# A change to a kernel

A Trainium2 kernel in raw Bass. Each change is traced through the code before it is run; then its result is given, and at the end why.

## The inputs

From the reference program:

~~~python
kernel_name = 'mk_xattn_ffn_d1_seqx_r4_129f37'
~~~

The reference program's inputs, by name, type and shape:

~~~text
x: float32 [4, 512, 512]
ctx_1024: float32 [4, 512, 256]
L0_xattn_Wq: float32 [128, 256]
L0_xattn_bq: float32 [128]
L0_xattn_Wk: float32 [128, 256]
L0_xattn_bk: float32 [128]
L0_ffn_gate_cp: float32 [8134]
L0_ffn_up_cp: float32 [8134]
L0_ffn_down_cp: float32 [8134]
~~~

## The kernel

This version passes the check below. Parts that the changes do not touch are left out, as marked.

~~~python
import numpy as np
import concourse.bass as bass
from concourse import mybir
from contextlib import ExitStack
BF16 = mybir.dt.np(mybir.dt.bfloat16)
B, TOK, HID, CTX, DK, INTER = 4, 512, 512, 256, 128, 2048
NCTRL = int(INTER * HID / 128.9)
STEP = (NCTRL - 1) / (INTER * HID - 1)
PERIOD = 1 / STEP
P = 128
NT = HID // P
CLS = 4
MT = INTER // P
G_NODES = 4 * CLS + 1
G_FN = 2 * G_NODES
G_K = 3 * G_FN
# ... lines 17 to 19 left out
D_EDGES = (0, 32, 64, 94, 130, 164, 196, 227, 262, 292, 327, 355, 387, 421, 453, 485, 521, 552, 582, 617, 650, 685,
# ... lines 21 to 23 left out
D_CELLS = len(D_EDGES) - 1
D_NODES = len(D_EDGES)
D_LIVE = 64
# ... lines 27 to 34 stand in the diff
S2, S3 = 256.0, 2048.0
EPS = 1e-5
def hermite(u):
# ... lines 38 to 59 left out
    r2 = x**2 - (value * e**2 + slope * 2 * e * width * STEP)
    r3 = x**3 - (value * e**3 + slope * 3 * e**2 * width * STEP)
# ... lines 62 to 64 left out
    first = PERIOD * (1 - (start - np.floor(start)))
# ... lines 66 to 78 left out
    down = (np.searchsorted(D_EDGES, np.arange(INTER), side="right") - 1) % CLS
# ... lines 80 to 86 left out
def constants():
# ... lines 88 to 92 left out
    part = np.arange(G_K) // G_FN
# ... lines 94 to 98 left out
    jump = {2: np.array([0.5, -1, 0, 1, -0.5]), 3: np.array([0.5, -2, 3, -2, 0.5])}
    pick = np.zeros((2, 2, 2, 32, CLS, 2, P))
    r2, r3 = np.zeros((P, INTER)), np.zeros((P, INTER))
# ... lines 102 to 112 left out
        mid, half = (phase.max() + phase.min()) / 2, (phase.max() - phase.min()) / 2
# ... lines 114 to 137 left out
    basis, spread = np.zeros((P, MT, D_LIVE)), np.zeros((HALF, MT, P))
# ... lines 139 to 144 left out
    r2, r3 = np.zeros((P, MT, CLS, 2, BLK)), np.zeros((P, MT, CLS, 2, BLK))
    for m in range(MT):
# ... lines 147 to 152 left out
        spread[k, m, np.arange(P)] = 0.5 / S2
        both = np.stack(cell_residual(tiles[m][:, None], left[k][:, None], right[k][:, None], place[k]))
        both = both.reshape(2, P, CLS, CLS, BLK)
        r2[:, m], r3[:, m] = both[:, :, :, blocks(w)]
        both[:, :, :, blocks(w)] = 0
        if both.any():
# ... lines 159 to 165 stand in the diff
    f32, f32r, bf16, fp16 = mybir.dt.float32, mybir.dt.float32r, mybir.dt.bfloat16, mybir.dt.float16
    ALU, ACT, AX = mybir.AluOpType, mybir.ActivationFunctionType, mybir.AxisListType
    ctx = ExitStack()
    with ctx:
        def sb(name, shape, dt, stack=ctx):
            return stack.enter_context(nc.sbuf_tensor(name, shape, dt))
        def sem(name):
            return ctx.enter_context(nc.semaphore(name))
        wqk = sb("wqk", [P, 2, CTX // P, DK], f32)
# ... lines 175 to 183 left out
        gu_r = [sb(f"{n}_r", [P, CLS, CLS * P], f32r) for n in ("gate", "up")]
        gu_v = [sb(f"{n}_v", [G_K, MT, P], f32r) for n in ("gate", "up")]
        d_v = sb("d_v", [P, 2, HID], f32r)
        d_u = sb("d_u", [P, MT, 2, P], f32r)
        ctxT = sb("ctxT", [P, CTX // P, TOK], f32)
        qk = sb("qk", [P, 2, TOK], f32)
# ... lines 190 to 199 stand in the diff
        bst1, bst2 = sb("bst1", [P, NT, 6], f32), sb("bst2", [P, NT, 6], f32)
        mv1, mv2 = sb("mv1", [P, NT, 2], f32), sb("mv2", [P, NT, 2], f32)
# ... lines 202 to 210 stand in the diff
        basis_f = sb("basis_f", [P, MT, D_LIVE], f32, prep)
        coef = sb("coef", [2 * WROWS, 2, CLS, G_K], f32, prep)
        prod2 = sb("prod2", [P, 2, 2, HID], f32, prep)
        win = sb("win", [P, INTER], f32, prep)
# ... lines 215 to 229 stand in the diff
        inter = sb("inter", [P, 3, TOK], f32)
        il = sb("il", [P, 2, TOK], f32r)
        zd = sb("zd", [P, 2, TOK], f32r)
# ... lines 233 to 239 stand in the diff
            first, n = 2 * w, 16 if w + 1 < CLS else 15
            row = d_u[:, CLS * w:CLS * (w + 1), part]
            if w + 1 < CLS:
                return row.rearrange("p m (q e) -> p m q e", e=8)[:, :, :, first:first + 4]
            return row[:, :, first:first + 8 * n].rearrange("p m (q e) -> p m q e", e=8)[:, :, :, 0:4]
# ... lines 245 to 247 left out
        def in_tiles(psum):
            return psum[0:G_K, :].rearrange("p (w n) -> p w n", w=CLS)
        bank = [ctx.enter_context(nc.psum_tensor(f"bank{n}", [P, 512], f32)) for n in range(8)]
        gbank, ubank, obank = bank[0:2], bank[2:4], bank[0:4]
        zgbank, zdbank = bank[4], bank[5]
        abank = bank[6:8]
# ... lines 254 to 260 stand in the diff
            stats2 mv2_done ve2_done rstd2_done xn2_done xn2T_mm xn2r_done xn2l_done
            wqk_hi wqk_split basis_hi basis_split ctx_hi ctx_split qkl_done
            x1_kept zg_mm zg_hi zg_done g_mm u_mm silu_done mult_done ih_done il_done zd_mm zd_hi zd_done
            out_mm out_added"""
        s = {n: sem(n) for n in names.split()}
        def first(b):
            return isinstance(b, int) and b == 0
        def attention_only(st):
            st.constants()
            st.qk(0)
            for t in range(2):
                st.softmax(0, t)
                st.energy(0, t)
            for a in range(4):
                st.split_windows(a)
                st.powers(a)
# ... lines 277 to 287 stand in the diff
            st.residual(1)
            for t in range(2):
                st.prob_t(0, t)
            st.spread(3)
            st.residual(2)
# ... lines 293 to 315 left out
            st.residual(6)
            st.add_xm(0, 0)
            st.xm(0, 2)
            for u in range(6, 8):
                st.node_weights(u)
            st.residual(7)
# ... lines 322 to 356 stand in the diff
                st.split_ctx(a)
            st.activate(b, 0)
            st.activate(b, 1)
            st.round_inter(b, 0)
            if a is not None:
                st.qk(a)
# ... lines 363 to 466 left out
            if a is not None:
# ... lines 468 to 470 left out
                st.cast_t(a, 2)
            st.down(b, 3, range(MT))
            if a is not None:
                for t in range(2, 4):
                    st.norm_t(a, t)
                st.cast_t(a, 3)
# ... lines 477 to 483 stand in the diff
        @block.sync
        def _(sp):
            def load(dst, name, signal):
                sp.dma_start(dst, d[name]).then_inc(s[signal], 16)
            def load_window(n, name):
                rows = d[name].rearrange("(r q) n -> r (q n)", q=P // WROWS)
                sp.dma_start(win[WROWS * n:WROWS * (n + 1), :], rows).then_inc(s["win_in"], 16)
            load(wqk[:, 1], "wkT", "wqk_in")
            load(wqk[:, 0], "wqT", "wqk_in")
            sp.dma_start(ctxT[:], d["ctxT"][0]).then_inc(s["ctx_in"], 16)
# ... lines 494 to 501 left out
            load(r2g[:], "g_r2", "r_in")
            load(r3g[:], "g_r3", "r_in")
            load(power[:], "g_power", "power_in")
            load(coef[:].rearrange("p u a n -> p u (a n)"), "g_coef", "coef_in")
            load(g_low[:], "g_low", "coef_in")
            load(ident[:], "ident", "ident_in")
# ... lines 508 to 522 stand in the diff
            def fetch(src, b):
                return d[src][bass.ds(b, 1)].rearrange("a p t n -> (a p) t n")
            def batch(b, more):
                sp.wait_ge(s["xn2_done"], NT * (b + 1))
                sp.wait_ge(s["x1_kept"], b + 1)
                sp.dma_start(x[:], fetch("x", b + 1)).then_inc(s["x_in"], 16)
                sp.wait_ge(s["xn2T_mm"], NT * (b + 1))
                sp.dma_start(xT[:], fetch("xT", b + 1)).then_inc(s["xt_in"], 16)
                if more:
                    sp.wait_ge(s["ctx_split"], b + 1)
                    sp.dma_start(ctxT[:], fetch("ctxT", b + 2)).then_inc(s["ctx_in"], 16)
                for t in range(NT):
                    store(b, t)
            sp.wait_ge(s["qk_mm"], 2)
# ... lines 537 to 544 left out
        def _(act):
            class Stages:
# ... lines 547 to 552 left out
                def qk(b):
                    for n in range(2):
                        act.wait_ge(s["qk_mm"], 2 * b + n + 1)
# ... lines 556 to 558 left out
                        dst = qk if first(b) else qk_h
                        nc.scalar.activation(dst[:, n], abank[n][:], ACT.Identity, bias=bqk[:, n:n + 1]).then_inc(s["qk_done"], 1)
                def split_ctx(b):
                    act.wait_ge(s["ctx_in"], 16 * (b + 1))
                    act.wait_ge(s["xm_mm"], NT * b)
                    nc.scalar.activation(ctx_h, ctxT[:], ACT.Copy).then_inc(s["ctx_hi"], 1)
                def split_weights():
                    act.wait_ge(s["wqk_in"], 2 * 16)
                    nc.scalar.activation(wqk_h[:], wqk[:], ACT.Copy).then_inc(s["wqk_hi"], 1)
# ... lines 568 to 573 stand in the diff
                    pass
                def softmax(b, t):
# ... lines 576 to 581 stand in the diff
                    pass
                def scale(b):
                    pass
                def spread(r):
                    pass
                def residual(r):
                    pass
                def prob_t(b, t):
# ... lines 590 to 595 stand in the diff
                    if not (isinstance(b, int) and b == 0):
                        act.wait_ge(s["u_mm"], MT * b)
                    nc.scalar.activation(xh[:], xT[:], ACT.Copy).then_inc(s["xh_done"], 1)
                def powers(a):
                    pass
                def node_weights(u):
                    n, a = u // CLS, u % CLS
                    act.wait_ge(s["node_mm"], u + 1)
                    nc.scalar.activation(gu_v[n][:, a:MT:CLS], in_tiles(bank[4 + u % 2]), ACT.Copy).then_inc(s["node_hi"], 1)
                def down_nodes():
# ... lines 606 to 616 stand in the diff
                    act.wait_ge(s["du_zero"], 1)
                    for w in range(CLS):
                        nc.scalar.activation(live(0, w), live_basis(w), ACT.Copy).then_inc(s["du_hi"], 1)
                def xm(b, t):
                    pass
                def add_xm(b, t):
                    act.wait_ge(s["xm_mm"], NT * b + t + 1)
# ... lines 624 to 628 left out
                    nc.scalar.activation(xm_[:, t % 2], abank[t % 2][:], ACT.Identity, bias=nmr1[:, t:t + 1],
                                         scale=rstd1[:, t:t + 1]).then_inc(s["xm_scaled"], 1)
                def cast_t(b, t):
                    act.wait_ge(s["xn2T_mm"], NT * b + t + 1)
                    nc.scalar.activation(xn2r[:, t], abank[t % 2][:], ACT.Copy).then_inc(s["xn2r_done"], 1)
                def norm_t(b, t):
                    pass
# ... lines 636 to 642 stand in the diff
                def gate_up(b, m):
                    pass
                def activate(b, m):
                    act.wait_ge(s["g_mm"], MT * b + m + 1)
                    if m >= 3:
                        act.wait_ge(s["il_done"], MT * b + m - 2)
                    nc.scalar.activation(inter[:, m % 3], gbank[m % 2][:], ACT.Silu).then_inc(s["silu_done"], 1)
                def round_inter(b, m):
                    act.wait_ge(s["mult_done"], MT * b + m + 1)
                    nc.scalar.activation(ih[:, m], inter[:, m % 3], ACT.Copy).then_inc(s["ih_done"], 1)
                def down_basis(b, m):
                    pass
                def down_split(b):
                    act.wait_ge(s["zd_mm"], MT * (b + 1))
                    act.wait_ge(s["energy_mm"], NT * (b + 1) if isinstance(b, int) and b == B - 1 else NT * (b + 2))
                    nc.scalar.activation(zd[:, 0], zdbank[:], ACT.Copy).then_inc(s["zd_hi"], 1)
                def down(b, t, tiles):
                    pass
                def down_tail(b, t):
                    pass
# ... lines 663 to 665 left out
        def _(dve):
            V = nc.vector
            class Stages:
# ... lines 669 to 684 left out
                def split_ctx(b):
                    dve.wait_ge(s["ctx_hi"], b)
                    V.tensor_tensor(ctx_l, ctxT[:], ctx_h.bitcast(f32), ALU.subtract).then_inc(s["ctx_split"], 1)
                def split_weights():
                    dve.wait_ge(s["wqk_hi"], 1)
                    V.tensor_tensor(wqk_l[:], wqk[:], wqk_h[:].bitcast(f32), ALU.subtract).then_inc(s["wqk_split"], 1)
# ... lines 691 to 693 left out
                def stats(b):
# ... lines 695 to 700 left out
                    for t in range(NT):
                        last = V.bn_aggr(mv1[:, t], bst1[:, t])
                    last.then_inc(s["mv1_done"], 1)
                def mean_shift(b):
                    dve.wait_ge(s["rstd1_done"], b + 1)
                    V.scalar_tensor_tensor(nmr1[:], mv1[:, :, 0], -1.0, rstd1[:], ALU.mult, ALU.mult).then_inc(s["nmr_done"], 1)
                def energy(b, t):
                    pass
                def softmax(b, t):
                    dve.wait_ge(s["energy_mm"], NT * b + t + 1)
                    V.tensor_reduce(nmax[:, t:t + 1], abank[t % 2][:], AX.X, ALU.max, negate=True).then_inc(s["max_done"], 1)
                def scale(b):
                    dve.wait_ge(s["exp_done"], NT * (b + 1))
                    V.reciprocal(rinv[:], rsum[:]).then_inc(s["rinv_done"], 1)
                    dve.wait_ge(s["rinv_done"], b + 1)
                    for t in range(NT):
                        V.tensor_scalar(prob[:, t], prob[:, t], rinv[:, t:t + 1], None, ALU.mult).then_inc(s["prob_done"], 1)
                def spread(r):
                    pass
                def residual(r):
                    dve.wait_ge(s["res_mm"], r + 1)
                    if r == 0:
# ... lines 723 to 743 stand in the diff
                def node_weights(u):
                    n, a = u // CLS, u % CLS
                    if u == 0:
                        dve.wait_ge(s["coef_in"], 2 * 16)
                    dve.wait_ge(s["node_hi"], u + 1)
                    part = gu_v[n][:, a:MT:CLS]
                    V.scalar_tensor_tensor(part, part.bitcast(f32), g_low[:, 1:2], in_tiles(bank[4 + u % 2]), ALU.mult, ALU.add).then_inc(s["node_done"], 1)
                def down_nodes():
                    dve.wait_ge(s["dtap_mul"], 4)
                    V.tensor_tensor(d_coef[:, 0:2], d_coef[:, 0:2], d_coef[:, 2:4], ALU.add).then_inc(s["dtap_sum"], 1)
                    dve.wait_ge(s["dtap_sum"], 1)
                    V.tensor_tensor(d_coef[:, 0], d_coef[:, 0], d_coef[:, 1], ALU.add).then_inc(s["dtap_sum"], 1)
# ... lines 756 to 762 left out
                    V.scalar_tensor_tensor(ja, jb, 2.0, ja, ALU.mult, ALU.add).then_inc(s["jump_d"], 1)
                    V.scalar_tensor_tensor(knots[:, 0], knots[:, 1], -4.0, knots[:, 0], ALU.mult, ALU.add).then_inc(s["jump_c"], 1)
# ... lines 765 to 767 left out
                    V.scalar_tensor_tensor(jb, knots[:, 0], S2 / S3, knots[:, 2], ALU.mult, ALU.add).then_inc(s["jump_d"], 1)
                    for k in range(2):
                        dve.wait_ge(s["jump_hi"], k + 1)
                        V.tensor_tensor(jump[k][HALF:P], (ja, jb)[k][HALF:P], jump[k][HALF:P], ALU.subtract).then_inc(s["jump_split"], 1)
# ... lines 772 to 774 left out
                        V.tensor_tensor(live(1, w), live_basis(w), live(0, w).bitcast(f32), ALU.subtract).then_inc(s["du_done"], 1)
                def xm(b, t):
                    pass
# ... lines 778 to 789 left out
                def cast_t(b, t):
                    dve.wait_ge(s["xn2r_done"], NT * b + t + 1)
                    V.tensor_tensor(xn2l[:, t], abank[t % 2][:], xn2r[:, t].bitcast(f32), ALU.subtract).then_inc(s["xn2l_done"], 1)
                def norm_t(b, t):
                    pass
                def project(b):
                    dve.wait_ge(s["zg_hi"], b + 1)
                    V.scalar_tensor_tensor(zg[:], zg[:].bitcast(f32), g_low[:, 0:1], zgbank[0:G_K, :], ALU.mult, ALU.add).then_inc(s["zg_done"], 1)
                def gate_up(b, m):
                    pass
                def activate(b, m):
                    dve.wait_ge(s["silu_done"], MT * b + m + 1)
                    dve.wait_ge(s["u_mm"], MT * b + m + 1)
                    V.tensor_tensor(inter[:, m % 3], inter[:, m % 3], ubank[m % 2][:], ALU.mult).then_inc(s["mult_done"], 1)
                def round_inter(b, m):
                    pass
                def down_basis(b, m):
                    pass
                def down_split(b):
                    dve.wait_ge(s["zd_hi"], b + 1)
                    V.tensor_tensor(zd[:, 1], zdbank[:], zd[:, 0].bitcast(f32), ALU.subtract).then_inc(s["zd_done"], 1)
                def down(b, t, tiles):
                    pass
                def down_tail(b, t):
                    dve.wait_ge(s["out_mm"], NT * b + t + 1)
                    dve.wait_ge(s["x1_kept"], b + 1)
                    V.tensor_tensor(xres[:, t], xres[:, t], obank[t][:], ALU.add).then_inc(s["out_added"], 1)
# ... lines 817 to 822 left out
        def _(pool):
            G = nc.gpsimd
            class Stages:
# ... lines 826 to 829 left out
                def qk(b):
                    pass
                def split_ctx(b):
                    pass
                def split_weights():
                    pass
                def split_basis():
                    pass
                def stats(b):
                    pool.wait_ge(s["consts_set"], 1)
                    pool.wait_ge(s["mv1_done"], b + 1)
                    G.tensor_tensor(ve1[:], mv1[:, :, 1], eps[:], ALU.add).then_inc(s["ve1_done"], 1)
                    pool.wait_ge(s["ve1_done"], b + 1)
                    G.tensor_tensor(rstd1[:], ve1[:], neghalf[:], ALU.pow).then_inc(s["rstd1_done"], 1)
                def energy(b, t):
                    pass
                def softmax(b, t):
                    pass
                def mean_shift(b):
                    pass
                def scale(b):
                    pass
                def spread(r):
# ... lines 853 to 867 stand in the diff
                    pass
                def split_x(b):
                    pass
                def powers(a):
# ... lines 872 to 874 left out
                    c = slice(a * HID, (a + 1) * HID)
                    G.tensor_tensor(power[:, c], power[:, c], win[0:2 * WROWS, c], ALU.mult).then_inc(s["power_done"], 1)
                def node_weights(u):
                    pass
                def down_nodes():
                    pool.wait_ge(s["dnode_in"], 32)
# ... lines 881 to 887 stand in the diff
                    G.tensor_tensor(jb, knots[:, 3], knots[:, 1], ALU.subtract).then_inc(s["jump_sums"], 1)
                    pool.wait_ge(s["jump_sums"], 2)
                    G.tensor_tensor(knots[:, 0], knots[:, 0], knots[:, 4], ALU.add).then_inc(s["jump_sums"], 1)
                    G.tensor_tensor(knots[:, 1], knots[:, 1], knots[:, 3], ALU.add).then_inc(s["jump_sums"], 1)
# ... lines 892 to 895 left out
                def xm(b, t):
                    pass
                def add_xm(b, t):
                    pool.wait_ge(s["mv2_done"], NT * b + t + 1)
                    G.tensor_tensor(ve2[:, t:t + 1], mv2[:, t, 1:2], eps[:, t:t + 1], ALU.add).then_inc(s["ve2_done"], 1)
                    pool.wait_ge(s["ve2_done"], NT * b + t + 1)
                    G.tensor_tensor(rstd2[:, t:t + 1], ve2[:, t:t + 1], neghalf[:, t:t + 1], ALU.pow).then_inc(s["rstd2_done"], 1)
                def cast_t(b, t):
                    pass
# ... lines 905 to 911 stand in the diff
                    pool.wait_ge(s["out_stored"], 16 * NT * b + 1)
                    G.tensor_tensor(xres[:], x[:], ones[:].broadcast_to([P, NT, HID]), ALU.mult).then_inc(s["x1_kept"], 1)
                def gate_up(b, m):
                    pass
                def activate(b, m):
                    pass
                def round_inter(b, m):
                    pool.wait_ge(s["ih_done"], MT * b + m + 1)
                    if m >= 2:
                        pool.wait_ge(s["zd_mm"], MT * b + m - 1)
                    G.tensor_tensor(il[:, m % 2], inter[:, m % 3], ih[:, m].bitcast(f32), ALU.subtract).then_inc(s["il_done"], 1)
                def down_basis(b, m):
                    pass
                def down_split(b):
                    pass
                def down(b, t, tiles):
                    pass
                def down_tail(b, t):
                    pass
            program(pool, Stages)
        @block.tensor
        def _(pe):
            mm = nc.tensor.matmul
            class Stages:
# ... lines 936 to 956 left out
                def split_ctx(b):
                    pass
                def split_weights():
                    pass
                def split_basis():
                    pass
                def stats(b):
                    pass
                def energy(b, t):
# ... lines 966 to 973 left out
                    if first(b):
                        last = mm(abank[t % 2][:], qk_[:, 0, c], qk_[:, 1], start=True, stop=True)
                    else:
                        mm(abank[t % 2][:], qk_h[:, 0, c], qk_h[:, 1], start=True, stop=False)
                        mm(abank[t % 2][:], qk_l[:, 0, c], qk_h[:, 1], start=False, stop=False)
                        last = mm(abank[t % 2][:], qk_h[:, 0, c], qk_l[:, 1], start=False, stop=True)
                    last.then_inc(s["energy_mm"], 1)
                def softmax(b, t):
                    pass
                def mean_shift(b):
                    pass
                def scale(b):
                    pass
                def residual(r):
                    pass
                def spread(r):
                    if r >= 2:
                        pe.wait_ge(s["res_mul"], 2 * (r - 1))
                    if r < CLS:
# ... lines 993 to 1010 stand in the diff
                        pe.wait_ge(s["prob_done"], NT * (b + 1))
                    if t >= 2:
                        pe.wait_ge(s["pl_done"], NT * b + t - 1)
                    for m in range(NT):
                        last = nc.tensor.transpose(abank[t % 2][:, m * P:(m + 1) * P], prob[:, m, t * P:(t + 1) * P], ident[:])
                    last.then_inc(s["pT_mm"], 1)
                def split_prob(b, t):
                    pass
                def split_x(b):
                    pass
# ... lines 1021 to 1050 left out
                def add_xm(b, t):
                    pass
                def norm_t(b, t):
# ... lines 1054 to 1058 left out
                    for l in range(NT):
                        last = nc.tensor.transpose(abank[t % 2][:, l * P:(l + 1) * P], xn2[:, l, t * P:(t + 1) * P], ident[:])
                    last.then_inc(s["xn2T_mm"], 1)
                def cast_t(b, t):
                    pass
                def project(b):
# ... lines 1065 to 1067 left out
                    for a in range(CLS):
                        pe.wait_ge(s["xn2l_done"], NT * b + a + 1)
                        mm(zgbank[0:G_K, :], g_basis_h[:, a], xn2r[:, a], start=a == 0, stop=False)
                        mm(zgbank[0:G_K, :], g_basis_l[:, a], xn2r[:, a], start=False, stop=False)
                        last = mm(zgbank[0:G_K, :], g_basis_h[:, a], xn2l[:, a], start=False, stop=a == CLS - 1)
                    last.then_inc(s["zg_mm"], 1)
                def gate_up(b, m):
                    w, a = m // CLS, m % CLS
# ... lines 1076 to 1082 stand in the diff
                        if m >= 2:
                            pe.wait_ge(s[read], MT * b + m - 1)
                        mm(dst[m % 2][:], gu_r[n][:, a, w * P:(w + 1) * P], xn2r[:, a], start=True, stop=False)
                    for n, (dst, done) in enumerate(((gbank, "g_mm"), (ubank, "u_mm"))):
                        mm(dst[m % 2][:], gu_v[n][:, m], zg[:], start=False, stop=True).then_inc(s[done], 1)
                def activate(b, m):
                    pass
                def round_inter(b, m):
                    pass
                def down_basis(b, m):
                    if m == 0:
                        pe.wait_ge(s["zd_done"], b)
                    pe.wait_ge(s["ih_done"], MT * b + m + 1)
                    mm(zdbank[:], d_u[:, m, 0], ih[:, m], start=m == 0, stop=False)
                    mm(zdbank[:], d_u[:, m, 1], ih[:, m], start=False, stop=False)
                    pe.wait_ge(s["il_done"], MT * b + m + 1)
                    mm(zdbank[:], d_u[:, m, 0], il[:, m % 2], start=False, stop=m == MT - 1).then_inc(s["zd_mm"], 1)
                def down_split(b):
                    pass
                def down(b, t, tiles):
                    if t == 0:
# ... lines 1104 to 1109 stand in the diff
                        mm(in_blocks(obank[t][:], m // CLS), ih[:, m, t * P:(t + 1) * P], d_r[:, m], start=m == 0, stop=False, skip_group_check=True)
                def down_tail(b, t):
                    if t == 0:
                        pe.wait_ge(s["zd_done"], b + 1)
                    for z, v in ((0, 0), (0, 1), (1, 0)):
                        last = mm(obank[t][:], zd[:, z, t * P:(t + 1) * P], d_v[:, v], start=False, stop=(z, v) == (1, 0), skip_group_check=True)
                    last.then_inc(s["out_mm"], 1)
            qk_, spread_ = qk, spread
            program(pe, Stages)
def kernel(x, ctx_1024, L0_xattn_Wq, L0_xattn_bq, L0_xattn_Wk, L0_xattn_bk, L0_ffn_gate_cp, L0_ffn_up_cp, L0_ffn_down_cp):
# ... lines 1120 to 1122 left out
    x, ctx_1024, wq, bq, wk, bk, gate, up, down = (np.asarray(a) for a in (
# ... lines 1124 to 1141 left out
~~~

## The check

Each version is built for the chip and then run in the instruction-level simulator with its race detector on. The run must end, and the outputs must be finite and agree with the reference within bounds. A version can fail by a data race, a semaphore race, a deadlock, NaN or inf, wrong values, a read of memory that it has not written, or a refusal by the build. The simulator fills memory that was never written with NaN and refuses most reads of bytes that still belong to an earlier tile.

## Change 1, to the kernel above

~~~diff
--- before.py
+++ after.py
@@ -27,8 +27,8 @@
 BLK = P // CLS
 SHIFT = 7
 STRIP = CLS * 2 * BLK
-PAIRS = MT // 2
-RES = 2 * CLS + PAIRS
+GATE_RES = 2 * CLS
+RING = 4
 LAG = 3
 HALF = 64
 WIDTH = PERIOD / 4
@@ -159,7 +159,8 @@
             raise ValueError("a break outside its blocks")
     c["d_basis"] = basis.reshape(P, MT * D_LIVE).astype(np.float32)
     c["d_spread"] = np.tile(spread.reshape(HALF, INTER), (2, 1)).astype(BF16)
-    c["d_r2"], c["d_r3"] = (r.reshape(P, MT * STRIP).astype(np.float16) for r in (r2, r3))
+    both = np.stack([r.reshape(P, MT, STRIP) for r in (r2, r3)], 2).astype(np.float16)
+    c["d_r"] = both.reshape(P, MT * 2 * STRIP)
     c["ident"] = np.eye(P, dtype=np.float32)
     return c, at, hidden, tiles
 def xattn_spline_ffn_kernel(nc: bass.Bass, d, out: bass.AP):
@@ -190,10 +191,15 @@
         x = sb("x", [P, NT, HID], f32)
         xT = sb("xT", [P, NT, TOK], f32)
         xh = sb("xh", [P, NT, TOK], f32r)
+        later = ExitStack()
+        prod_d = sb("prod_d", [P, RING, 2, STRIP], f32, later)
+        rd_b, rd_a = (sb(f"rd_{n}", [P, MT // 2, 2, STRIP], fp16, later) for n in "ba")
+        later.close()
         xl = sb("xl", [P, NT, TOK], f32r)
         prob = sb("prob", [P, NT, TOK], f32)
         ph = sb("ph", [P, NT, TOK], f32r)
         pl = sb("pl", [P, NT, TOK], f32r)
+        spread = sb("spread", [P, MT, P], bf16)
         nmax = sb("nmax", [P, NT], f32)
         rsum = sb("rsum", [P, NT], f32)
         rinv = sb("rinv", [P, NT], f32)
@@ -202,9 +208,9 @@
         ve1, ve2 = sb("ve1", [P, NT], f32), sb("ve2", [P, NT], f32)
         rstd1, rstd2 = sb("rstd1", [P, NT], f32), sb("rstd2", [P, NT], f32)
         nmr1 = sb("nmr1", [P, NT], f32)
-        xn2, xn2r, xn2l, xm = xT, xh, pl, qk
+        xn2, xn2r, xn2l, xm = xT, xh, xl, qk
         g_basis = qk[:].rearrange("p a n -> p (a n)")[:, 0:CLS * G_K].rearrange("p (a n) -> p a n", a=CLS)
-        ctx_h, ctx_l = xl[:, 0:2], xl[:, 2:4]
+        ctx_h, ctx_l = pl[:, 0:2], pl[:, 2:4]
         prep = ExitStack()
         power = sb("power", [2 * WROWS, INTER], f32, prep)
         pick = sb("pick", [P, 2, CLS, 2, P], bf16, prep)
@@ -215,15 +221,9 @@
         win_h, win_hl = (sb(n, [P, INTER], bf16, prep) for n in ("win_h", "win_hl"))
         r2g, r3g = (sb(n, [P, INTER], fp16, prep) for n in ("r2g", "r3g"))
         knots = sb("knots", [P, 5, HID], f32, prep)
-        spread = sb("spread", [P, MT, P], bf16, prep)
         d_coef = sb("d_coef", [P, 4, HID], f32, prep)
         d_pt = sb("d_pt", [P, 4, HID], f32, prep)
         prep.close()
-        again = ExitStack()
-        sb("pad2", [P, MT * STRIP + 2 * CLS * G_K + 4 * HID + INTER], f32, again)
-        rd3 = sb("rd3", [P, MT * STRIP], fp16, again)
-        rd2 = sb("rd2", [P, MT * STRIP], fp16, again)
-        again.close()
         d_r = sb("d_r", [P, MT, STRIP], f32r)
         ih = sb("ih", [P, MT, TOK], f32r)
         xres = sb("xres", [P, NT, HID], f32)
@@ -233,7 +233,7 @@
         zg = sb("zg", [G_K, TOK], f32r)
         qk_h, qk_l = sb("qk_h", [P, 2, TOK], f32r), zd
         ja, jb = (win[:, n * HID:(n + 1) * HID] for n in range(2))
-        jump = [knots[:, 3 + n, 0:HID // 2].bitcast(bf16) for n in range(2)]
+        jump = [wqk[:, n].rearrange("p c n -> p (c n)").bitcast(bf16) for n in range(2)]
         def in_blocks(row, w):
             return row.rearrange("p (g r l) -> p g r l", g=CLS, r=CLS)[:, :, blocks(w)]
         def live(part, w):
@@ -254,7 +254,7 @@
         names = """wqk_in bqk_in ident_in basis_in ctx_in x_in xt_in win_in pick_in power_in coef_in r_in rd_in dnode_in dbasis_in
             knot_in out_stored
             consts_set du_zero win_hi win_split power_done node_mm node_hi node_done
-            jump_sums jump_k2 jump_c jump_d jump_hi jump_split res_mm res_mul res_done
+            jump_sums jump_k2 jump_c jump_d jump_hi jump_split res_mm res_mul res_done dres_mm dres_mul dres_done spread_in
             dtap_mul dtap_sum dv_hi dv_done du_hi du_done
             qk_mm qk_done energy_mm max_done exp_done rinv_done prob_done pT_mm ph_done pl_done
             stats1 mv1_done ve1_done rstd1_done nmr_done xh_done xsplit_done xm_mm xm_scaled x1_added
@@ -277,11 +277,12 @@
             for t in range(2, 4):
                 st.energy(0, t)
                 st.softmax(0, t)
-            for r in range(2):
-                st.spread(r)
+            st.spread(0)
+            st.spread(1)
             st.residual(0)
             st.scale(0)
             st.split_basis()
+            st.split_weights()
             for u in range(2):
                 st.node_weights(u)
             st.spread(2)
@@ -322,35 +323,145 @@
             st.add_xm(0, 1)
             st.xm(0, 3)
             st.jumps()
-            for r in range(8, 10):
-                st.spread(r)
             st.add_xm(0, 2)
             st.add_xm(0, 3)
             st.down_factors()
-            st.split_weights()
             st.cast_t(0, 0)
             st.norm_t(0, 0)
-            st.residual(8)
-            st.spread(10)
             st.cast_t(0, 1)
             st.norm_t(0, 1)
-            st.residual(9)
-            st.spread(11)
-            st.residual(10)
-            st.spread(12)
             st.cast_t(0, 2)
             st.norm_t(0, 2)
-            st.residual(11)
-            st.spread(13)
-            st.residual(12)
-            st.spread(14)
             st.cast_t(0, 3)
             st.norm_t(0, 3)
             st.down_nodes()
-            st.residual(13)
-            st.spread(15)
-            for r in range(14, 16):
-                st.residual(r)
+        def ffn_first(st, b, a):
+            st.project(b)
+            for m in range(MT):
+                st.down_spread(m)
+                st.down_residual(m)
+            if True:
+                st.split_ctx(a)
+            st.activate(b, 0)
+            st.activate(b, 1)
+            st.round_inter(b, 0)
+            if True:
+                st.qk(a)
+            st.gate_up(b, 0)
+            st.activate(b, 2)
+            st.round_inter(b, 1)
+            for m in range(1, 3):
+                st.gate_up(b, m)
+            st.activate(b, 3)
+            st.round_inter(b, 2)
+            st.gate_up(b, 3)
+            st.activate(b, 4)
+            st.round_inter(b, 3)
+            st.down_basis(b, 0)
+            st.gate_up(b, 4)
+            st.down_basis(b, 1)
+            st.activate(b, 5)
+            st.round_inter(b, 4)
+            st.gate_up(b, 5)
+            st.activate(b, 6)
+            st.round_inter(b, 5)
+            st.down_basis(b, 2)
+            st.activate(b, 7)
+            st.round_inter(b, 6)
+            st.gate_up(b, 6)
+            st.down_basis(b, 3)
+            st.gate_up(b, 7)
+            st.down_basis(b, 4)
+            st.gate_up(b, 8)
+            st.down_basis(b, 5)
+            st.activate(b, 8)
+            st.round_inter(b, 7)
+            st.activate(b, 9)
+            st.round_inter(b, 8)
+            st.gate_up(b, 9)
+            st.activate(b, 10)
+            st.round_inter(b, 9)
+            st.down_basis(b, 6)
+            st.gate_up(b, 10)
+            st.down_basis(b, 7)
+            st.gate_up(b, 11)
+            st.down_basis(b, 8)
+            st.activate(b, 11)
+            st.round_inter(b, 10)
+            st.activate(b, 12)
+            st.round_inter(b, 11)
+            st.gate_up(b, 12)
+            st.activate(b, 13)
+            st.round_inter(b, 12)
+            st.activate(b, 14)
+            st.round_inter(b, 13)
+            st.down_basis(b, 9)
+            st.gate_up(b, 13)
+            st.down_basis(b, 10)
+            st.gate_up(b, 14)
+            st.down_basis(b, 11)
+            st.gate_up(b, 15)
+            st.activate(b, 15)
+            st.round_inter(b, 14)
+            st.round_inter(b, 15)
+            st.down_basis(b, 12)
+            if True:
+                st.split_x(a)
+                st.softmax(a, 0)
+                st.energy(a, 0)
+            st.down_basis(b, 13)
+            if True:
+                st.softmax(a, 1)
+                st.energy(a, 1)
+            st.down(b, 0, range(MT - LAG))
+            for m in range(14, 16):
+                st.down_basis(b, m)
+            if True:
+                st.energy(a, 2)
+            st.down_split(b)
+            if True:
+                st.energy(a, 3)
+                st.softmax(a, 2)
+            st.down(b, 0, range(MT - LAG, MT))
+            if True:
+                st.softmax(a, 3)
+            st.down(b, 1, range(MT))
+            if True:
+                st.scale(a)
+                st.split_prob(a, 0)
+                for t in range(2):
+                    st.prob_t(a, t)
+                st.split_prob(a, 1)
+            for t in range(2):
+                st.down_tail(b, t)
+            if True:
+                st.prob_t(a, 2)
+                st.split_prob(a, 2)
+                st.prob_t(a, 3)
+                st.split_prob(a, 3)
+                for t in range(3):
+                    st.xm(a, t)
+                st.stats(a)
+                st.mean_shift(a)
+                for t in range(2):
+                    st.add_xm(a, t)
+                st.xm(a, 3)
+                for t in range(2, 4):
+                    st.add_xm(a, t)
+                st.cast_t(a, 0)
+            st.down(b, 2, range(MT))
+            st.down_tail(b, 2)
+            if True:
+                st.cast_t(a, 1)
+                for t in range(2):
+                    st.norm_t(a, t)
+                st.cast_t(a, 2)
+            st.down(b, 3, range(MT))
+            if True:
+                for t in range(2, 4):
+                    st.norm_t(a, t)
+                st.cast_t(a, 3)
+            st.down_tail(b, 3)
         def ffn(st, b, a=None):
             st.project(b)
             if a is not None:
@@ -477,7 +588,8 @@
             st.down_tail(b, 3)
         def program(eng, st):
             attention_only(st)
-            with eng.Fori(0, B - 1) as b:
+            ffn_first(st, 0, 1)
+            with eng.Fori(1, B - 1) as b:
                 ffn(st, b, b + 1)
             ffn(st, B - 1)
         block = ctx.enter_context(nc.Block())
@@ -508,15 +620,17 @@
             sp.dma_start(xT[:], d["xT"][0]).then_inc(s["xt_in"], 16)
             sp.dma_start(x[:], d["x"][0]).then_inc(s["x_in"], 16)
             load(knots[:].rearrange("p w n -> p (w n)"), "d_knot", "knot_in")
-            load(spread[:].rearrange("p m n -> p (m n)"), "d_spread", "knot_in")
+            load(spread[:].rearrange("p m n -> p (m n)"), "d_spread", "spread_in")
             load(basis_f[:].rearrange("p m n -> p (m n)"), "d_basis", "dbasis_in")
             load(d_coef[:].rearrange("p k n -> p (k n)"), "d_coef", "dnode_in")
             load(d_pt[:].rearrange("p k n -> p (k n)"), "d_node", "dnode_in")
             sp.wait_ge(s["energy_mm"], NT)
             load(g_basis.rearrange("p a n -> p (a n)"), "g_basis", "basis_in")
-            sp.wait_ge(s["res_mul"], 4 * CLS)
-            load(rd2[:], "d_r2", "rd_in")
-            load(rd3[:], "d_r3", "rd_in")
+            half = d["d_r"].rearrange("p (h n) -> h p n", h=2)
+            sp.wait_ge(s["xm_mm"], NT)
+            sp.dma_start(rd_a[:].rearrange("p m k n -> p (m k n)"), half[0]).then_inc(s["rd_in"], 16)
+            sp.wait_ge(s["pT_mm"], NT)
+            sp.dma_start(rd_b[:].rearrange("p m k n -> p (m k n)"), half[1]).then_inc(s["rd_in"], 16)
             def store(b, t):
                 sp.wait_ge(s["out_added"], NT * b + t + 1)
                 sp.dma_start(out[bass.ds(b, 1), t].rearrange("a p n -> (a p) n"), xres[:, t]).then_inc(s["out_stored"], 16)
@@ -568,6 +682,10 @@
                 def split_basis():
                     act.wait_ge(s["basis_in"], 16)
                     nc.scalar.activation(g_basis_h[:], g_basis, ACT.Copy).then_inc(s["basis_hi"], 1)
+                def down_spread(m):
+                    pass
+                def down_residual(m):
+                    pass
                 def stats(b):
                     pass
                 def energy(b, t):
@@ -576,6 +694,7 @@
                     act.wait_ge(s["max_done"], NT * b + t + 1)
                     if t == 0 and not (isinstance(b, int) and b == 0):
                         act.wait_ge(s["pT_mm"], NT * b)
+                        act.wait_ge(s["dres_mul"], MT)
                     nc.scalar.activation(prob[:, t], abank[t % 2][:], ACT.Exp, bias=nmax[:, t:t + 1],
                                          accum_out=rsum[:, t:t + 1]).then_inc(s["exp_done"], 1)
                 def mean_shift(b):
@@ -590,6 +709,8 @@
                     pass
                 def split_prob(b, t):
                     act.wait_ge(s["pT_mm"], NT * b + t + 1)
+                    if t == 0 and not first(b):
+                        act.wait_ge(s["dres_mul"], MT)
                     nc.scalar.activation(ph[:, t], abank[t % 2][:], ACT.Copy).then_inc(s["ph_done"], 1)
                 def split_x(b):
                     act.wait_ge(s["xt_in"], 16 * (b + 1))
@@ -606,11 +727,13 @@
                     act.wait_ge(s["dtap_sum"], 2)
                     nc.scalar.activation(d_v[:, 0], d_coef[:, 0], ACT.Copy).then_inc(s["dv_hi"], 1)
                 def jump_inputs():
-                    act.wait_ge(s["knot_in"], 32)
+                    act.wait_ge(s["knot_in"], 16)
                     nc.scalar.activation(knots[:, 2], knots[:, 2], ACT.Copy, scale=0.75).then_inc(s["jump_k2"], 1)
                 def jumps():
                     for k in range(2):
                         act.wait_ge(s["jump_d"], k + 1)
+                        act.wait_ge(s["wqk_split"], 1)
+                        act.wait_ge(s["qk_mm"], 2)
                         nc.scalar.activation(jump[k], (ja, jb)[k], ACT.Copy).then_inc(s["jump_hi"], 1)
                 def down_factors():
                     act.wait_ge(s["dbasis_in"], 16)
@@ -636,7 +759,7 @@
                 def project(b):
                     act.wait_ge(s["zg_mm"], b + 1)
                     if isinstance(b, int) and b == 0 or not isinstance(b, int):
-                        act.wait_ge(s["res_done"], RES)
+                        act.wait_ge(s["res_done"], GATE_RES)
                         act.wait_ge(s["du_done"], CLS)
                         act.wait_ge(s["dv_done"], 1)
                     nc.scalar.activation(zg[:], zgbank[0:G_K, :], ACT.Copy).then_inc(s["zg_hi"], 1)
@@ -723,21 +846,34 @@
                         dve.wait_ge(s["r_in"], 32)
                     if r >= 2:
                         dve.wait_ge(s["res_done"], r - 1)
-                    if r == 2 * CLS:
-                        dve.wait_ge(s["rd_in"], 32)
-                    n = r % CLS if r < 2 * CLS else r - 2 * CLS
-                    for k, part in enumerate((r2g, r3g) if r < 2 * CLS else (rd2, rd3)):
+                    n = r % CLS
+                    for k, part in enumerate((r2g, r3g)):
                         V.tensor_tensor(prod2[:, r % 2, k], bank[2 * (r % 2) + k][:], part[:, n * HID:(n + 1) * HID], ALU.mult).then_inc(s["res_mul"], 1)
+                def down_spread(m):
+                    pass
+                def down_residual(m):
+                    dve.wait_ge(s["dres_mm"], m + 1)
+                    dve.wait_ge(s["rd_in"], 16 + 16 * (m >= MT // 2))
+                    if m == 0:
+                        dve.wait_ge(s["zg_mm"], 1)
+                    if m >= RING:
+                        dve.wait_ge(s["dres_done"], m - RING + 1)
+                    part = (rd_a, rd_b)[m // (MT // 2)][:, m % (MT // 2)].rearrange("p k n -> p (k n)")
+                    V.tensor_tensor(prod_d[:, m % RING].rearrange("p k n -> p (k n)"), zgbank[:], part, ALU.mult).then_inc(s["dres_mul"], 1)
                 def prob_t(b, t):
                     pass
                 def split_prob(b, t):
                     dve.wait_ge(s["ph_done"], NT * b + t + 1)
                     if t == 0 and not first(b):
-                        dve.wait_ge(s["zg_mm"], b)
+                        dve.wait_ge(s["qk_mm"], 2 * b + 2)
                     V.tensor_tensor(pl[:, t], abank[t % 2][:], ph[:, t].bitcast(f32), ALU.subtract).then_inc(s["pl_done"], 1)
                 def split_x(b):
                     dve.wait_ge(s["xh_done"], b + 1)
-                    dve.wait_ge(s["qk_mm"], 2 * b + 2)
+                    if first(b):
+                        pass
+                    else:
+                        dve.wait_ge(s["zg_mm"], b)
+                        dve.wait_ge(s["dres_done"], MT)
                     V.tensor_tensor(xl[:], xT[:], xh[:].bitcast(f32), ALU.subtract).then_inc(s["xsplit_done"], 1)
                 def powers(a):
                     pass
@@ -853,15 +989,17 @@
                     pass
                 def residual(r):
                     pool.wait_ge(s["res_mul"], 2 * r + 2)
-                    if r < 2 * CLS:
-                        dst = gu_r[r // CLS][:, r % CLS]
-                    else:
-                        if r == 2 * CLS:
-                            pool.wait_ge(s["node_mm"], 2 * CLS)
-                        if r == 2 * CLS + 6:
-                            pool.wait_ge(s["du_done"], CLS)
-                        dst = d_r[:, 2 * (r - 2 * CLS):2 * (r - 2 * CLS) + 2].rearrange("p m n -> p (m n)")
+                    dst = gu_r[r // CLS][:, r % CLS]
                     G.tensor_tensor(dst, prod2[:, r % 2, 0], prod2[:, r % 2, 1], ALU.add).then_inc(s["res_done"], 1)
+                def down_spread(m):
+                    pass
+                def down_residual(m):
+                    pool.wait_ge(s["dres_mul"], m + 1)
+                    if m == 0:
+                        pool.wait_ge(s["node_mm"], 2 * CLS)
+                        pool.wait_ge(s["res_mm"], GATE_RES)
+                        pool.wait_ge(s["du_done"], CLS)
+                    G.tensor_tensor(d_r[:, m], prod_d[:, m % RING, 0], prod_d[:, m % RING, 1], ALU.add).then_inc(s["dres_done"], 1)
                 def prob_t(b, t):
                     pass
                 def split_prob(b, t):
@@ -881,7 +1019,7 @@
                     for k in range(4):
                         G.tensor_tensor(d_coef[:, k], d_coef[:, k], d_pt[:, k], ALU.mult).then_inc(s["dtap_mul"], 1)
                 def jump_inputs():
-                    pool.wait_ge(s["knot_in"], 32)
+                    pool.wait_ge(s["knot_in"], 16)
                     pool.wait_ge(s["win_split"], CLS)
                     pool.wait_ge(s["power_done"], CLS)
                     G.tensor_tensor(ja, knots[:, 0], knots[:, 4], ALU.subtract).then_inc(s["jump_sums"], 1)
@@ -905,7 +1043,8 @@
                 def norm_t(b, t):
                     pass
                 def project(b):
-                    pool.wait_ge(s["res_done"], RES)
+                    pool.wait_ge(s["res_done"], GATE_RES)
+                    pool.wait_ge(s["jump_split"], 2)
                     pool.wait_ge(s["du_done"], CLS)
                     pool.wait_ge(s["dv_done"], 1)
                     pool.wait_ge(s["x1_added"], NT * (b + 1))
@@ -993,18 +1132,21 @@
                         pe.wait_ge(s["win_split"], r + 1)
                     if r == 0:
                         pe.wait_ge(s["pick_in"], 16)
-                    if r == 2 * CLS:
+                    c = slice(r % CLS * HID, (r % CLS + 1) * HID)
+                    for k in range(2):
+                        last = mm(bank[2 * (r % 2) + k][:], pick[:, r // CLS, r % CLS, k], win_hl[:, c], start=True, stop=True)
+                    last.then_inc(s["res_mm"], 1)
+                def down_spread(m):
+                    if m == 0:
+                        pe.wait_ge(s["zg_done"], 1)
+                        pe.wait_ge(s["spread_in"], 16)
                         pe.wait_ge(s["jump_split"], 2)
+                    pe.wait_ge(s["dres_mul"], m)
                     for k in range(2):
-                        dst = bank[2 * (r % 2) + k]
-                        if r < 2 * CLS:
-                            c = slice(r % CLS * HID, (r % CLS + 1) * HID)
-                            last = mm(dst[:], pick[:, r // CLS, r % CLS, k], win_hl[:, c], start=True, stop=True)
-                        else:
-                            for n in range(2):
-                                m = 2 * (r - 2 * CLS) + n
-                                last = mm(dst[:, n * STRIP:(n + 1) * STRIP], spread_[:, m], in_blocks(jump[k], m // CLS), start=True, stop=True)
-                    last.then_inc(s["res_mm"], 1)
+                        last = mm(zgbank[:, k * STRIP:(k + 1) * STRIP], spread_[:, m], in_blocks(jump[k], m // CLS), start=True, stop=True)
+                    last.then_inc(s["dres_mm"], 1)
+                def down_residual(m):
+                    pass
                 def prob_t(b, t):
                     if t == 0:
                         pe.wait_ge(s["ident_in"], 16)
@@ -1076,7 +1218,7 @@
                     if m == 0:
                         pe.wait_ge(s["zg_done"], b + 1)
                         pe.wait_ge(s["xn2r_done"], NT * (b + 1))
-                        pe.wait_ge(s["res_done"], RES)
+                        pe.wait_ge(s["res_done"], GATE_RES)
                         pe.wait_ge(s["du_done"], CLS)
                         pe.wait_ge(s["dv_done"], 1)
                     for n, (dst, read) in enumerate(((gbank, "silu_done"), (ubank, "mult_done"))):
@@ -1104,6 +1246,7 @@
                         if tiles[0] == 0:
                             pe.wait_ge(s["silu_done"], MT * b + MT - 1)
                         pe.wait_ge(s["ih_done"], MT * b + tiles[-1] + 1)
+                        pe.wait_ge(s["dres_done"], MT)
                     if t == 1:
                         pe.wait_ge(s["mult_done"], MT * (b + 1))
                     for m in tiles:
~~~

### Trace

1. The diff, hunk by hunk.
- Constants: PAIRS and RES go; GATE_RES = 8 and RING = 4 come. STRIP = 4·2·32 = 256.
- Constant data: `d_r2`/`d_r3` become one `d_r`, [P, 16·2·256] fp16.
- Buffers: stack `later` holds prod_d, rd_b, rd_a. xl, prob, ph, pl then reuse that space. spread moves out of prep.
- Aliases: xn2l moves from pl to xl, and ctx_h/ctx_l from xl to pl. The `again` stack goes. jump moves from knots to wqk.
- Semaphores: dres_mm, dres_mul, dres_done and spread_in are added.
- Program: split_weights moves earlier. Residual rounds 8..15 go. `ffn_first` peels batch 0 and runs 16 down_spread/down_residual rounds. Fori starts at 1.
- SP: spread gets spread_in. rd_a and rd_b load after `xm_mm` and `pT_mm`, both into rd_in.
- ACT, DVE, Pool, PE: new stages in zgbank, changed waits in softmax, spread, residual, split_prob, split_x, jump_inputs, jumps, project, gate_up and down.

2. Sizes and overlays. prod_d is 4·2·256·4 = 8192 B. rd_b and rd_a are 8·2·256·2 = 8192 B each. xl, prob, ph and pl are 8192 B each. So prod_d = xl, rd_b = prob, rd_a = ph, and pl is free of them. spread costs 4096 B outside prep and prep shrinks by 4096 B. prep now sums to 79040 B, from power (8192) to d_pt. The buffers over it, d_r 16384, ih 32768, xres 8192, inter 6144, il 4096, zd 4096, zg 2048 and qk_h 4096, sum to 77824 B. The peak is therefore unchanged.

3. d_r over prep. Bytes 0–16384 are power, pick and basis_f. Pool's m == 0 waits are `node_mm` 8, `res_mm` 8 and `du_done` 4, which cover the PE reads of power and pick and the DVE read of basis_f.

4. ih, xres and inter over prep. With res_done cut to 8, is win (ja, jb) still protected? PE's `down_spread(0)` waits `jump_split` 2, and gate_up follows on PE, so the `g_mm` that ACT awaits before it writes inter carries it. ih comes after `mult_done`, later still. xres reaches into knots, and Pool's project now waits `pool.wait_ge(s["jump_split"], 2)`. d_coef and d_pt are covered by dv_done. Nothing open there.

5. jump in wqk. wqk[:, n] is 256 f32, bitcast to 512 bf16, the old width. Readers of wqk are the batch 0 qk matmuls and the weight split; ACT's `jumps` waits `wqk_split` 1 and `qk_mm` 2. The definitions of wqk_h and wqk_l are in omitted lines, so whether the earlier split meets an alias cannot be told.

6. pl as ctx_h/ctx_l. For a = 1, ACT's `act.wait_ge(s["xm_mm"], NT * b)` gives 4: all batch 0 reads of pl are complete. DVE's ctx_l write follows ctx_hi. split_prob(1, 0) waits `qk_mm` 4, so the qk(1) matmuls have read pl before it is overwritten.

7. xl as xn2l and prod_d. cast_t writes xl after xn2r_done, which follows xn2T_mm. On PE xm(b, 3) precedes norm_t, and matmuls complete in program order, so the xm reads are over. prod_d's first write waits `zg_mm` 1, the last read of xn2l in batch 0. split_x(1) waits `zg_mm` 1 and `dres_done` 16. Both directions hold.

8. zgbank rounds. m = 0: PE waits `zg_done` 1, so ACT and DVE have read the projection. It writes columns 0–255 and 256–511, each start and stop, and nothing accumulates across them. m = 7: PE waits dres_mul ≥ 7, so multiply 6 has read the bank. m = 15: dres_mul ≥ 15. Slot m % 4: DVE at m = 4 waits dres_done ≥ 1, and at m = 15 waits ≥ 12, which frees its slot. Before the next project, PE's `down` waits dres_done 16. The bank has no conflict.

9. Operands. The DVE multiply takes one PSUM input and one fp16 SBUF input. Pool adds in SBUF only. The data order (m, k, strip) matches the bank's (k, strip) order.

10. prob and ph against rd_b and rd_a. SP loads rd_a after `xm_mm` 4, the last read of ph, and rd_b after `pT_mm` 4, the last read of prob. Later, ACT's softmax(1, 0) and split_prob(1, 0) wait dres_mul 16. These overwrites are ordered.

11. Deadlock? SP's new waits need xm(0, 3) and the transposes, neither of which needs rd or the next ctxT. DVE's down_residual needs dres_mm, rd_in, zg_mm and dres_done, all from earlier stages or smaller m. No cycle appears.

12. Completion count of rd_in. SP issues
`sp.dma_start(rd_a[:]...).then_inc(s["rd_in"], 16)`, then `sp.wait_ge(s["pT_mm"], NT)`, then the rd_b DMA with the same increment. Does anything wait for rd_a to land before rd_b is issued? The only wait between them is pT_mm ≥ 4. That already holds, because xm_mm ≥ 4 needed split probabilities made from all four transposes. So both DMAs are in flight together.

13. DVE reads with `dve.wait_ge(s["rd_in"], 16 + 16 * (m >= MT // 2))`. For m = 0..7 the value is 16, for m = 8..15 it is 32. The Trainium skill's DMA page states that completion is not FIFO per issuing engine, and that two in-flight DMAs sharing one semaphore can fill an intermediate count: increments of the second stand in for missing ones of the first. A value of 16 can thus come in part from rd_b, while rd_a is unfinished.

14. Is there another line that orders rd_a before m = 0? The remaining DVE waits are dres_mm 1 and zg_mm 1. PE's waits ahead of dres_mm are zg_done, spread_in and jump_split. None descends from rd_a's completion. The wait for 16 stays ambiguous. The old code waited for the sum 32, where the ambiguity does not exist.

15. The other shared counts. knot_in now has one DMA and a wait of 16, with spread_in split off, so it is clean. dnode_in waits for the full 32. The rd_in intermediate wait stands alone among the changed lines.

16. Weighing. Space, overlays, bank use and progress all close. The remaining fault is the wait for 16 on rd_in, which either of two unordered DMA increments can meet. It is structural, whatever the timing, and a race detector should report it as a semaphore race at the rd_b increment or at down_residual(0). A consequent read of rd_a before it lands would be secondary. The forecast is a semaphore race; the main doubt is whether the detector treats DMAs issued from one queue as ordered.

Verdict before the run: it fails with a semaphore race (chance of passing: 22 in 100).

### Result

The version failed with a semaphore race.

~~~text
SemaphoreRace: DVE (I-858) waits for semaphore $112 rd_in >= 16, which can be met by SP (I-79) (incremented it to 16) and also by SP (I-81) (incremented it to 32): on hardware the wait may pass after either.
~~~

## Trying a fix

Steps 12 to 14 found it. I-858 is a `down_residual` wait of the first half, for 16; I-79 is the `rd_a` load, I-81 the `rd_b` load. The repair must order the second increment behind the first; a wait on SP between the two loads does.

~~~diff
--- before.py
+++ after.py
@@ -631,4 +631,5 @@
             sp.dma_start(rd_a[:].rearrange("p m k n -> p (m k n)"), half[0]).then_inc(s["rd_in"], 16)
             sp.wait_ge(s["pT_mm"], NT)
+            sp.wait_ge(s["rd_in"], 16)
             sp.dma_start(rd_b[:].rearrange("p m k n -> p (m k n)"), half[1]).then_inc(s["rd_in"], 16)
             def store(b, t):
~~~

At SP's new wait only the `rd_a` load can have incremented `rd_in`, so 16 means that it landed, and every `rd_b` increment follows the counted ones. The wait adds no cycle: `rd_a` needs only `xm_mm` 4, already awaited. No buffer or count changes. The remaining risk is a second fault hidden so far, likeliest where the `wqk` or `pl` overlays meet left-out lines, or in the peeled batch. Chance of passing: 82 in 100.

The patched version passed the check.

The run confirms that SP's `sp.wait_ge(s["rd_in"], 16)` cures the race and that no second fault shows in the simulator; the patched version was not run on a chip. The two loads no longer overlap, and SP issues its later DMAs only after `rd_a` has landed. Ordering the second increment behind the first was not the only repair: a semaphore for each half would also have removed the race, and would have kept that overlap.

## Why change 1 failed

The deciding rule comes from the Trainium skill's DMA page: up to 16 engines each add 1 when their own share lands, so an intermediate count of two DMAs in flight does not tell whose data has landed. An increment that a wait does not count is safe when it is ordered after the wait, or after the increments that the wait counted; the `rd_b` increment was ordered after neither. The first version's wait for 32 protected these lines before the change.

A chip could be harmed (not run): DVE could multiply by bytes of rd_a that have not landed and leave wrong values in `d_r`, which `down` reads for every batch.

The trace in hindsight. The forecast was right. Steps 12 and 13 decided it, and step 14 excluded another ordering through `dres_mm` or `zg_mm`. Step 1 is wrong in one detail: it says that `pl` reuses the space of the stack `later`. The three buffers there take 24576 bytes, which `xl`, `prob` and `ph` fill, and `pl` lies past them, as step 2 says. The forecast does not rest on it. The sums in step 2 recount to 79040 and 77824 bytes, and the ring waits in step 8 to 1 and 12.

The result settles step 16's doubt for this wait: without an SP wait on `rd_in` between them, the detector does not take the increments of the `rd_a` and `rd_b` loads as ordered. The alias question that step 5 left open over `wqk_h` and `wqk_l` did no harm in the simulator, since the patched version keeps that early split. Steps 6, 7 and 10 lean on bodies of `xm` that are left out. The trace named no second fault, and the run of the patched version showed none.

To carry over. When one load is split into two DMAs that share a semaphore and the reader begins to wait for the first one's 16, check that the second is issued only after the first has completed or after the reader's wait has passed, or that each has its own semaphore.
